# A change to a kernel

A Trainium2 kernel in raw Bass for eight cores. Each change is traced through the code before it is run; then its result is given, and at the end why.

## The inputs

From the reference program:

~~~python
kernel_name = 'mk_seq_postln_d2_jaxref_1024_fb6f44'
~~~

The reference program's inputs, by name, type and shape, before any split over the cores:

~~~text
L0_attn_x: float32 [8, 2048, 1024]
L0_attn_W_aiv: float32 [1024, 3072]
L0_attn_decay_bias: float32 [1024]
L0_attn_W_mix: float32 [1024, 1024]
L0_attn_b_mix: float32 [1024]
L0_ffn_packed_weight: int32 [262144]
L0_ffn_weight_scale: float32 [1]
L0_ffn_bias: float32 [1024]
L1_attn_W_qkv: float32 [1024, 3072]
L1_attn_b_qkv: float32 [3072]
L1_attn_W_out: float32 [1024, 1024]
L1_attn_b_out: float32 [1024]
L1_attn_rel_emb_k: float32 [129, 64]
L1_attn_rel_emb_v: float32 [129, 64]
L1_ffn_wqkv: float32 [2, 1024, 1536]
L1_ffn_q_scale: float32 [2, 64]
L1_ffn_k_scale: float32 [2, 64]
L1_ffn_wo: float32 [2, 512, 1024]
L1_ffn_ln_g: float32 [2, 1024]
L1_ffn_ln_b: float32 [2, 1024]
L1_ffn_w1: float32 [2, 1024, 5460]
L1_ffn_b1: float32 [2, 5460]
L1_ffn_w2: float32 [2, 2730, 1024]
L1_ffn_b2: float32 [2, 1024]
~~~

## The kernel

This version passes the check below. Parts that the changes do not touch are left out, as marked.

~~~python
import math
import numpy as np
from contextlib import ExitStack
import concourse.bass as bass
import concourse.mybir as mybir
from concourse.alu_op_type import AluOpType as OP
F32 = mybir.dt.float32
BF16 = mybir.dt.bfloat16
I32 = mybir.dt.int32
AF = mybir.ActivationFunctionType
AX = mybir.AxisListType
D = 1024
T = 2048
NDT = D // 128
NTT = T // 128
# ... lines 16 to 27 left out
class Ctx:
# ... lines 29 to 31 left out
        self.dram = {}
        self.stage_sems = []
    def sem(self, name):
        s = self.nc.alloc_semaphore(name)
        self.stage_sems.append(s)
        return s
# ... lines 38 to 41 left out
    def keep(self, name, shape, dt=F32):
        return self.es.enter_context(self.nc.sbuf_tensor(name, list(shape), dt))
    def local(self, es, name, shape, dt=F32):
        return es.enter_context(self.nc.sbuf_tensor(name, list(shape), dt))
def stage_scan(c):
    nc, dram = c.nc, c.dram
    xt, xb, hb, pm, pb = c.xt, c.xb, c.hb, c.pm, c.pb
# ... lines 49 to 75 left out
    with ExitStack() as es:
# ... lines 77 to 89 left out
        with nc.Block() as block:
            @block.sync
            def _(q):
                q.dma_start(out=c.identf[:], in_=dram["c_id_f32"]).then_inc(id_in, 16)
                for i in range(NTT):
                    q.dma_start(out=xt[i], in_=dram["x"][128 * i:128 * (i + 1), :]).then_inc(x_in[i], 16)
# ... lines 96 to 124 left out
            def _(q):
                q.wait_ge(id_in, 16)
                for i in range(NTT):
                    q.wait_ge(x_in[i], 16)
                    for half in range(2):
# ... lines 130 to 135 left out
                        for k in range(4):
                            j = half * 4 + k
                            t = q.transpose(pm[:, bank * 512 + 128 * k:bank * 512 + 128 * (k + 1)],
                                            xt[i][:, 128 * j:128 * (j + 1)], c.identf[:])
# ... lines 140 to 159 left out
            def _(q):
# ... lines 161 to 165 left out
                for i in range(NTT):
                    q.wait_ge(x_tr, 2 * i + 1)
                    q.activation(out=wide(c.XB[:, 0:4 * T])[:, :, 128 * i:128 * (i + 1)],
                                 in_=wide(pm[:, 512 * (2 * i % 4):512 * (2 * i % 4 + 1)], 128), func=AF.Copy).then_inc(xa_ev)
                def exps(j):
                    q.wait_ge(l_sum, j + 1)
                    q.activation(out=A[j % 3], in_=B[j % 3], func=AF.Relu, bias=c.cmisc[:, 3:4])
                    q.drain()
                    q.activation(out=A[j % 3], in_=A[j % 3], func=AF.Exp, scale=-1.0, bias=c.cmisc[:, 3:4]).then_inc(inv_out)
# ... lines 175 to 177 left out
                for j in range(NDT):
# ... lines 179 to 182 left out
                    for nb in range(NB):
                        t = q.activation(out=a[:, blk(nb)], in_=psum_of(j, "a")[:, blk(nb)], func=AF.Sigmoid, bias=c.dbc[:, j:j + 1])
# ... lines 185 to 194 left out
                    q.activation(out=b, in_=b, func=AF.Sqrt, scale=-1.0, bias=c.cmisc[:, 0:1]).then_inc(a_root)
# ... lines 196 to 201 left out
            def _(q):
# ... lines 203 to 205 left out
                def signal(j):
                    q.wait_ge(i_sig, j + 1)
                    q.wait_ge(v_mm, j + 1)
                    q.tensor_tensor(out=C[j % 3], in0=psum_of(j, "v")[:, 0:T], in1=C[j % 3], op=OP.mult).then_inc(iv_out)
                    q.wait_ge(a_root, j + 1)
                    q.drain()
                    q.scalar_tensor_tensor(out=C[j % 3], in0=B[j % 3], scalar=1e-4, in1=C[j % 3], op0=OP.max, op1=OP.mult).then_inc(s_done)
                def run_decay(j):
                    q.wait_ge(a_ln, j + 1)
                    q.drain()
                    q.tensor_tensor_scan(out=B[j % 3], data0=mask[:], data1=A[j % 3], initial=0.0, op0=OP.mult, op1=OP.add).then_inc(l_sum)
                def states(j):
# ... lines 218 to 220 left out
                    q.tensor_tensor(out=cs, in0=A[j % 3], in1=cs, op=OP.mult).then_inc(w_done)
                    q.drain()
                    q.tensor_tensor_scan(out=cs, data0=mask[:], data1=cs, initial=0.0, op0=OP.mult, op1=OP.add)
# ... lines 224 to 227 left out
                    q.tensor_tensor(out=g3, in0=starts(cd, 63), in1=starts(cs, 63), op=OP.mult)
                    q.tensor_tensor_scan(out=G2[:], data0=G1[:], data1=G1[:], initial=1.0, op0=OP.mult, op1=OP.bypass)
# ... lines 230 to 234 left out
                    q.tensor_tensor(out=G3[:], in0=G3[:], in1=G1[:], op=OP.mult)
# ... lines 236 to 238 left out
                    q.tensor_tensor(out=G2[:], in0=G2[:], in1=G3[:], op=OP.mult)
# ... lines 240 to 245 left out
                    q.tensor_tensor(out=hb[j], in0=cs, in1=cd, op=OP.mult).then_inc(h_done)
# ... lines 247 to 259 left out
                for i in range(NTT):
                    bank = (2 * i + 1) % 4
                    q.wait_ge(x_tr, 2 * i + 2)
                    q.tensor_copy(out=wide(c.XB[:, 4 * T:8 * T])[:, :, 128 * i:128 * (i + 1)],
                                  in_=wide(pm[:, 512 * bank:512 * (bank + 1)], 128)).then_inc(xv_ev)
# ... lines 265 to 285 left out
def wide(ap2d, w=T):
    return ap2d.rearrange("p (d t) -> p d t", t=w)
def row_stats(q, st, src, k):
    q.bn_stats(out=st[:, 6 * k:6 * k + 6], in_=src)
def row_moments(q, st, mv, sc):
# ... lines 291 to 293 left out
    return q.tensor_scalar(out=sc[:, 2:3], in0=mv[:, 0:1], scalar1=-1.0, scalar2=None, op0=OP.mult)
def row_rates(q, c, mv, sc):
    q.activation(out=sc[:, 3:4], in_=mv[:, 1:2], func=AF.Ln, bias=c.cmisc[:, 1:2])
    q.drain()
    q.activation(out=sc[:, 0:1], in_=sc[:, 3:4], func=AF.Exp, scale=-0.5)
    q.drain()
    q.activation(out=sc[:, 1:2], in_=sc[:, 2:3], func=AF.Identity, scale=sc[:, 0:1])
    q.drain()
def stage_mid(c):
    nc, dram = c.nc, c.dram
    xt, hb, pm, pb = c.xt, c.hb, c.pm, c.pb
    ld = c.sem("m_ld")
# ... lines 306 to 319 left out
    xh_ok = c.sem("m_xh")
    xT_in = [c.sem(f"m_xtin{k}") for k in range(3)]
    with ExitStack() as es:
        loc = lambda n, s, d=F32: c.local(es, "m_" + n, s, d)
# ... lines 324 to 338 left out
        xh = [loc(f"xh{k}", (128, D), BF16) for k in range(3)]
        pA = [pm[:, 0:1024], pm[:, 1024:2048]]
        pF = [pb[:, 0:1024], pb[:, 1024:2048]]
        with nc.Block() as block:
            @block.sync
            def _(q):
                def turn_k(t):
# ... lines 346 to 348 left out
                    q.dma_start_transpose(out=wide(kT[t % 2][:], 128), in_=kq[t % 2][:]).then_inc(kT_in[t % 2], 16)
                def turn_x(t):
                    q.wait_ge(xh_ok, t + 1)
                    q.dma_start_transpose(out=wide(c.XB[:])[:, :, 128 * t:128 * (t + 1)], in_=xh[t % 3][:]).then_inc(xT_in[t % 3], 16)
                q.dma_start(out=wsc[:], in_=bass.AP(dram["wscale"].tensor, 0, [[0, 128], [1, 1]])).then_inc(ld, 16)
                for t in range(2):
                    q.dma_start(out=xt[t], in_=dram["x"][128 * t:128 * (t + 1), :]).then_inc(x_in[t], 16)
                q.dma_start(out=fbB[:], in_=bass.AP(dram["fbias"].tensor, 0, [[0, 128], [1, D]])).then_inc(ld, 16)
                for t in range(2, NTT):
                    q.dma_start(out=xt[t], in_=dram["x"][128 * t:128 * (t + 1), :]).then_inc(x_in[t], 16)
                for i in range(2, NTT + 6):
# ... lines 360 to 363 left out
                    if i - 6 >= 8:
                        q.wait_ge(y2, i - 5)
                        q.dma_start(out=bass.AP(dram["sc_xspill"].tensor, ((i - 14) // 2) * 128 * T + (i % 2) * D, [[T, 128], [1, D]]),
                                    in_=xt[i - 6]).then_inc(c.x_part, 16)
# ... lines 368 to 397 left out
            def _(q):
                def first(t):
                    x = xt[t]
# ... lines 401 to 409 left out
                def peaks(t):
# ... lines 411 to 414 left out
                    q.tensor_reduce(out=a[:, 0:1].rearrange("p (a o) -> p a o", a=1), in_=xt[t].rearrange("p (a j) -> p a j", a=1),
# ... lines 416 to 420 left out
                    q.tensor_scalar(out=dq[t % 4][:], in0=a[:, 1:2], scalar1=wsc[:, 0:1], scalar2=1.0 / 127.0, op0=OP.mult, op1=OP.mult)
                    q.drain()
                    q.tensor_scalar(out=rq[t % 2][:], in0=rq[t % 2][:], scalar1=127.0, scalar2=None, op0=OP.mult).then_inc(peak)
                def second(t):
                    q.wait_ge(f_mm, t + 1)
                    q.wait_ge(b_add, t + 1)
                    q.scalar_tensor_tensor(out=xt[t], in0=pF[t % 2], scalar=dq[t % 4][:, 0:1], in1=xt[t], op0=OP.mult, op1=OP.add).then_inc(r2)
                def second_scale(t):
                    x = xt[t]
# ... lines 430 to 437 left out
                q.wait_ge(ld, 32)
# ... lines 439 to 448 left out
            def _(q):
                def norm1(t):
                    q.wait_ge(s1, t + 1)
                    row_rates(q, c, mv1[t % 2], sc1[t % 2])
                    q.activation(out=xt[t], in_=xt[t], func=AF.Identity, scale=sc1[t % 2][:, 0:1], bias=sc1[t % 2][:, 1:2]).then_inc(y1)
                def whole(t):
                    q.wait_ge(peak, t + 1)
                    q.activation(out=Uq[:], in_=xt[t], func=AF.Identity, scale=rq[t % 2][:, 0:1], bias=mg[:, 0:1]).then_inc(u_done)
# ... lines 457 to 459 left out
                    q.activation(out=kq[t % 2][:], in_=Uq[:], func=AF.Identity, bias=mg[:, 1:2]).then_inc(k_done)
                def norm2(t):
# ... lines 462 to 465 left out
                    q.activation(out=xh[t % 3][:], in_=xt[t], func=AF.Identity, scale=sc2[t % 2][:, 0:1], bias=sc2[t % 2][:, 1:2]).then_inc(xh_ok)
                    q.activation(out=xt[t], in_=xt[t], func=AF.Identity, scale=sc2[t % 2][:, 0:1], bias=sc2[t % 2][:, 1:2]).then_inc(y2)
# ... lines 468 to 475 left out
            def _(q):
                q.wait_ge(ld, 32)
                for t in range(NTT):
                    q.wait_ge(u_done, t + 1)
                    q.tensor_tensor(out=xt[t], in0=xt[t], in1=fbB[:], op=OP.add).then_inc(b_add)
# ... lines 481 to 486 left out
def stage_rel_setup(c, VE, tabs):
    nc, dram = c.nc, c.dram
    xb, pm, pb = c.xb, c.pm, c.pb
    ld = c.sem("r_ld")
# ... lines 491 to 502 left out
    tab = c.sem("r_tab")
# ... lines 504 to 510 left out
    with ExitStack() as es:
        loc = lambda n, s, d=BF16: c.local(es, n, s, d)
# ... lines 513 to 534 left out
        with nc.Block() as block:
            @block.sync
            def _(q):
                rk = dram["rel_emb_kT"]
                q.dma_start(out=selq[:], in_=dram["c_selq"]).then_inc(sel_in, 16)
                q.dma_start(out=bqc[:], in_=dram["b_qkvT"]).then_inc(ld, 16)
                q.dma_start(out=pkT[0:64, :], in_=rk).then_inc(ld, 16)
                q.dma_start(out=pkT[64:128, :], in_=rk).then_inc(ld, 16)
# ... lines 543 to 560 left out
            def _(q):
                q.wait_ge(sel_in, 16)
                q.wait_ge(ld, 48)
# ... lines 564 to 568 left out
            def _(q):
# ... lines 570 to 595 left out
                q.wait_ge(tab, 2)
# ... lines 597 to 601 left out
                for n in range(32):
                    tt, half = n // 2, n % 2
                    if n >= 4:
                        q.wait_ge(v_ev, n - 3)
                    for d in range(NDT):
                        t = q.matmul(pm[:, blk(n % 4)], xb[d][:, tt * 128:(tt + 1) * 128], w3[2][d][:, half * 512:(half + 1) * 512],
# ... lines 608 to 610 left out
            def _(q):
# ... lines 612 to 618 left out
                q.wait_ge(tab, 1)
                for n in range(64):
# ... lines 621 to 624 left out
                    if side == 0:
                        q.activation(out=sqb[n % 2][:], in_=pm[:, blk(nb)], func=AF.Square, bias=bq8[:, d8:d8 + 1], scale=0.125).then_inc(sq)
                    else:
                        q.activation(out=sqb[n % 2][:], in_=pm[:, blk(nb)], func=AF.Square, bias=bqc[:, 8 + d8:9 + d8]).then_inc(sq)
                        if nb == 0 and d8 >= 2:
                            q.wait_ge(out_qk[d8 % 2], 16 * (4 + 2 * (d8 // 2)))
                        q.activation(out=st1[d8 % 2][:, blk(nb)], in_=pm[:, blk(nb)], func=AF.Identity, bias=bkl[:, d8:d8 + 1]).then_inc(ev_a)
# ... lines 632 to 639 left out
            def _(q):
                q.wait_ge(ld, 48)
                q.tensor_scalar(out=bq8[:], in0=bqc[:, 0:8], scalar1=0.125, scalar2=None, op0=OP.mult)
                q.tensor_scalar(out=bkl[:], in0=bqc[:, 8:16], scalar1=pkT[:, 0:1], scalar2=None, op0=OP.add)
                q.tensor_scalar(out=bkr[:], in0=bqc[:, 8:16], scalar1=pkT[:, 128:129], scalar2=None, op0=OP.add).then_inc(tab)
                q.tensor_tensor(out=pks[:], in0=pkT[0:64, :], in1=pkT[0:64, :], op=OP.mult).then_inc(tab)
# ... lines 646 to 650 left out
                for n in range(64):
                    side, d8, nb = n // 32, (n % 32) // 4, n % 4
                    if side == 0:
# ... lines 654 to 656 left out
                        q.tensor_scalar(out=st0[d8 % 2][:, blk(nb)], in0=pm[:, blk(nb)], scalar1=0.125, scalar2=bq8[:, d8:d8 + 1],
                                        op0=OP.mult, op1=OP.add).then_inc(ev_v)
# ... lines 659 to 668 left out
                for tt in range(NTT):
                    q.tensor_copy(out=bass.AP(VE[tt], 64, [[1056, 128], [66, 16], [1, 2]]),
# ... lines 671 to 681 left out
                q.tensor_scalar(out=MQS, in0=qn, scalar1=kmx[:, 1:2], scalar2=-1.0, op0=OP.mult, op1=OP.mult).then_inc(n_fin)
# ... lines 683 to 686 left out
                for n in range(32):
                    tt, half = n // 2, n % 2
                    q.wait_ge(v_mm, n + 1)
                    q.tensor_tensor(out=bass.AP(VE[tt], 66 * 8 * half, [[1056, 128], [66, 8], [1, 64]]),
# ... lines 691 to 695 left out
def stage_rel_heads(c, VE, tabs):
    nc, dram = c.nc, c.dram
    XB, xr, hb, pm, pb = c.XB, c.xr, c.hb, c.pm, c.pb
# ... lines 699 to 732 left out
    with ExitStack() as es:
        loc = lambda n, s, d=BF16: c.local(es, n, s, d)
# ... lines 735 to 753 left out
        def a_tile(g, kt, c0, c1):
            base = 8192 * (g % 2) + 512 * kt
            return XB[:, base + c0:base + c1]
        def a_diag(g, qt0, n, shift, p0, p1):
            base = 8192 * (g % 2) + 512 * (qt0 + shift) + 128 * (qt0 % 4)
            return bass.AP(XB, p0 * 16384 + base, [[16384, p1 - p0], [640, n], [1, 128]])
        def tiles4(t, n=4, c0=0):
            return t[:, 128 * c0:128 * (c0 + n)].rearrange("p (t q) -> p t q", t=n)
        with nc.Block() as block:
# ... lines 763 to 1011 left out
            def _(q):
# ... lines 1013 to 1024 left out
                def band_out(g):
# ... lines 1026 to 1031 left out
                    q.tensor_tensor(out=a_diag(g, 4 * qb, 4, 0, 0, 128), in0=tiles4(trp),
                                    in1=bass.AP(low, 0, [[128, 128], [0, 4], [1, 128]]), op=OP.mult)
                    q.tensor_tensor(out=tiles4(Aup[g % 2]), in0=tiles4(trp),
                                    in1=bass.AP(up, 0, [[128, 128], [0, 4], [1, 128]]), op=OP.mult)
# ... lines 1036 to 1048 left out
                def invert(h):
# ... lines 1050 to 1054 left out
                    q.tensor_tensor(out=zr[:, 16:32], in0=zc[:, 16:32], in1=zr[:, 0:16], op=OP.mult).then_inc(z_rec)
                def normalise(h, k):
# ... lines 1057 to 1059 left out
                    q.tensor_tensor(out=u, in0=u, in1=zib[0:64, blk(k)], op=OP.mult)
                    q.drain()
                    t = q.scalar_tensor_tensor(out=hb[h // 2][64 * (h % 2):64 * (h % 2) + 64, blk(k)], in0=lzb[:, blk(k)], scalar=pvZ[64:128, 0:1],
                                               in1=u, op0=OP.mult, op1=OP.add)
# ... lines 1064 to 1078 left out
                        add_bias(g)
                    if g + 3 < NG:
                        qr_out(g + 3, 0)
                    if 0 <= g - 1 < NG:
                        rel_out(g - 1)
                    if 0 <= g - 2 < NG - 1:
                        values_out(g - 2)
                    if g == NG:
                        values_out(g - 1)
                    if g < NG:
                        band_out(g)
                    if g + 3 < NG:
                        qr_out(g + 3, 1)
                    if g >= 6 and g % NQB == 2 and (g - 6) // NQB < NH:
                        invert((g - 6) // NQB)
                    if g >= 8:
                        normalise((g - 8) // NQB, g % NQB)
def qk_weights(c, side, d):
    o = T * (2 * side + d // 2) + 1024 * (d % 2)
    return c.U[:, o:o + 1024]
def load_qk(q, c, L):
    for side in range(2):
        for d in range(4):
            dd = 4 * (1 - side) + d
            q.dma_start(out=qk_weights(c, side, d),
                        in_=bass.AP(c.dram["l1f_wqk"].tensor, (L * 8 + dd) * 128 * 1024, [[1024, 128], [1, 1024]])).then_inc(c.wqk_in[side], 16)
# ... lines 1105 to 1110 stand in the diff
    b_rows = c.sem("r_brows")
    mm = c.sem("r_omm")
    r_done = c.sem("r_odone")
# ... lines 1114 to 1122 stand in the diff
        bB = loc("bB", (96, D))
        part = loc("part", (96, D), BF16)
        brow = loc("brow", (96, D), BF16)
        bone = loc("bone", (96, 128), BF16)
# ... lines 1127 to 1169 stand in the diff
                for d in (6, 7):
                    q.dma_start(out=wo[d], in_=dram["W_out"][128 * d:128 * (d + 1), :]).then_inc(wo_in, 16)
                q.wait_ge(wo_in, 32)
                load_qk(q, c, 0)
                for t in range(NTT):
                    move(t)
                    spill(t)
            @block.tensor
            def _(q):
                def project(t):
                    if t >= 2:
                        q.wait_ge(r_done, t - 1)
                    for half in range(2):
                        for d in range(NDT):
                            q.matmul(pA[t % 2][:, 512 * half:512 * half + 512], hb[d][:, 128 * t:128 * (t + 1)],
                                     wo[d][:, 512 * half:512 * half + 512], start=(d == 0), stop=False)
                    if t == 0:
                        q.wait_ge(b_rows, 1)
                    for half in range(2):
                        m = q.matmul(pA[t % 2][:, 512 * half:512 * half + 512], bone[:], brow[:, 512 * half:512 * half + 512],
                                     start=False, stop=True)
                    m.then_inc(mm)
                q.wait_ge(c.wout_in, 96)
                q.wait_ge(wo_in, 32)
                for t in range(NTT):
                    project(t)
            @block.vector
            def _(q):
                def bias_rows():
                    q.memset(brow[:], 0.0)
                    q.memset(bone[:], 1.0)
                    q.wait_ge(ld, 16)
                    for k in range(3):
                        q.tensor_copy(out=part[:], in_=bB[:])
                        q.drain()
                        r = q.tensor_copy(out=brow[32 * k:32 * k + 1, :], in_=part[32 * k:32 * k + 1, :])
                        if k < 2:
                            q.tensor_tensor(out=bB[:], in0=bB[:], in1=part[:], op=OP.subtract)
                            q.drain()
                    r.then_inc(b_rows)
                def summed(t):
                    x = xt[t]
                    q.wait_ge(mm, t + 1)
                    if t == 8:
                        q.wait_ge(x_back, 64)
                    q.tensor_tensor(out=x, in0=pA[t % 2], in1=x, op=OP.add).then_inc(r_done)
                    q.drain()
                    row_stats(q, st[t % 2], x[:, 0:512], 0)
                    row_stats(q, st[t % 2], x[:, 512:1024], 1)
                    if t >= 2:
                        q.wait_ge(y_done, t - 1)
                    row_moments(q, st[t % 2], mv[t % 2], sc[t % 2]).then_inc(s_done)
                bias_rows()
                q.memset(xs[0][0:1, :], 0.0)
                for t in range(NTT):
                    summed(t)
            @block.scalar
            def _(q):
# ... lines 1228 to 1238 stand in the diff
def stage_shift(c):
    nc, xt, pm, pb = c.nc, c.xt, c.pm, c.pb
    xh_ok = [c.sem(f"s_xh{k}") for k in range(2)]
    x_tr = c.sem("s_xtr")
    lo_ev = c.sem("s_lo")
    hi_ev = c.sem("s_hi")
    with ExitStack() as es:
        xh = [c.local(es, f"s_xh{k}", (128, D), BF16) for k in range(4)]
        xlo = [pm[:, 512 * k:512 * k + 256].bitcast(BF16) for k in range(4)]
        xhi = [pb[:, 512 * k:512 * k + 256].bitcast(BF16) for k in range(4)]
        with nc.Block() as block:
            @block.gpsimd
            def _(q):
                load_qk(q, c, 1)
                for t in range(1, NTT, 2):
                    if t >= 4:
                        q.wait_ge(x_tr, t - 3)
                    q.tensor_copy(out=xh[t % 4][:], in_=xt[t]).then_inc(xh_ok[1])
            @block.tensor
            def _(q):
                for t in range(NTT):
                    q.wait_ge(xh_ok[t % 2], t // 2 + 1)
                    if t >= 4:
                        q.wait_ge(lo_ev, t - 3)
                        q.wait_ge(hi_ev, t - 3)
                    for d in range(NDT):
                        m = q.matmul((xlo, xhi)[d // 4][t % 4][:, 128 * (d % 4):128 * (d % 4 + 1)], xh[t % 4][:, 128 * d:128 * (d + 1)], c.identb[:],
# ... lines 1266 to 1268 left out
            def _(q):
                def halve(t):
                    if t >= 4:
                        q.wait_ge(x_tr, t - 3)
                    q.tensor_copy(out=xh[t % 4][:], in_=xt[t]).then_inc(xh_ok[0])
                halve(0)
                q.memset(wide(c.U[:, 4 * T:8 * T])[:, :, 0:1], 0.0)
                halve(2)
                for t in range(NTT):
                    n = 128 if t < NTT - 1 else 127
                    q.wait_ge(x_tr, t + 1)
                    q.tensor_copy(out=wide(c.U[:, 4 * T:8 * T])[:, :, 128 * t + 1:128 * t + 1 + n],
                                  in_=wide(xhi[t % 4], 128)[:, :, 0:n]).then_inc(hi_ev)
# ... lines 1282 to 1284 left out
            def _(q):
                for t in range(NTT):
                    q.wait_ge(x_tr, t + 1)
                    q.activation(out=wide(c.XB[:, 0:4 * T])[:, :, 128 * t:128 * (t + 1)],
                                 in_=wide(xlo[t % 4], 128), func=AF.Copy).then_inc(lo_ev)
def stage_rel_attention(c):
    with ExitStack() as es:
        loc = lambda n, s, d=BF16: c.local(es, n, s, d)
        VE = [loc(f"VE{t}", (128, 1056)) for t in range(NTT)]
        tabs = {"pekE": loc("pekE", (64, 256)), "Ct": loc("Ct", (128, 66)), "pvZ": loc("pvZ", (128, 1), F32),
                "zbuf": loc("zbuf", (1, 512)), "low": loc("low", (128, 128)), "up": loc("up", (128, 128))}
        stage_rel_setup(c, VE, tabs)
        c.end_of_block()
        stage_rel_heads(c, VE, tabs)
def stage_layer(c, L):
    P = f"l{L}_"
    with ExitStack() as es:
        loc = lambda n, s, d=BF16: c.local(es, P + n, s, d)
        gbc = loc("gbc", (128, NDT), F32)
        bbc = loc("bbc", (128, NDT), F32)
        b1c = loc("b1c", (128, 44), F32)
        u = [c.U[:, T * k:T * (k + 1)] for k in range(8)]
        hsh = c.xb[0:4] + u[4:8]
        wb = [loc("w1b0", (128, 2048))]
        w1_in = [c.sem(P + f"w1in{k}") for k in range(2)]
        with ExitStack() as ev:
            V = [c.R0[:, 520 * t:520 * (t + 1)] for t in range(NTT - 1)] + [c.local(ev, P + "V", (128, 520), BF16)[:]]
            stage_qkv_rotary(c, P, L, hsh, u, V, gbc, bbc, b1c, wb)
            stage_attention_out(c, P, L, V, hsh, gbc, bbc, wb, w1_in)
        wb.append(loc("w1b1", (128, 2048)))
        stage_ffn(c, P, L, hsh, b1c, wb, w1_in)
def stage_qkv_rotary(c, P, L, hsh, u, V, gbc, bbc, b1c, wb):
    nc, dram = c.nc, c.dram
    hb, pm, pb = c.hb, c.pm, c.pb
# ... lines 1319 to 1324 stand in the diff
    sq = c.sem(P + "sq")
    nsum = c.sem(P + "nsum")
    nrow = c.sem(P + "nrow")
    inv = c.sem(P + "inv")
    hilo = c.sem(P + "hilo")
    rot = c.sem(P + "rot")
    cosp = c.sem(P + "cosp")
    sinp = c.sem(P + "sinp")
    rsum = c.sem(P + "rsum")
    spread = c.sem(P + "spread")
    done = c.sem(P + "done")
    v_mm = c.sem(P + "vmm")
    v_ev = c.sem(P + "vev")
    with ExitStack() as es:
        loc = lambda n, s, d=BF16: c.local(es, P + n, s, d)
        T1 = [c.xb[4], c.xb[5]]
        T2 = [c.xb[6], c.xb[7]]
        qsc = loc("qsc", (128, 4), F32)
        rotm = loc("rotm", (128, 128))
        w2 = [[qk_weights(c, k, d) for d in range(4)] for k in range(2)]
        wv = c.R1
        rawb = [wb[0][:, 512 * k:512 * (k + 1)] for k in range(3)]
        sqb = [loc(f"sqb{k}", (128, 512)) for k in range(2)]
        t1 = [loc(f"t1_{k}", (128, 512), F32) for k in range(2)]
        t2 = [loc(f"t2_{k}", (128, 512), F32) for k in range(2)]
        nr = loc("nr", (8, 512), F32)
        ihl = [loc(f"ihl{k}", (40, 512)) for k in range(2)]
        rps = [pb[:, 0:512], pb[:, 512:1024]]
        nps = pb[0:8, 1024:1536]
        sps = pb[:, 1536:2048]
        def out_tile(n):
            return hb[(4 if n < 16 else 0) + n % 4][:, blk((n // 4) % 4)]
        with nc.Block() as block:
            @block.sync
            def _(q):
# ... lines 1360 to 1367 stand in the diff
                for half in range(2):
                    for k in range(22):
                        n, p0 = (128, 0) if k < 21 else (42, 64 * (1 - half))
                        q.dma_start(out=b1c[p0:p0 + n, 22 * half + k:22 * half + k + 1],
                                    in_=col(dram["l1f_b1"], L * 5460 + half * 2730 + 128 * k, n)).then_inc(c.lay_in, 16)
                q.wait_ge(c.lay_in, 16 * 60 * (L + 1))
            @block.gpsimd
            def _(q):
                q.dma_start(out=wv[:], in_=bass.AP(dram["l1f_wv"].tensor, L * 128 * 4096, [[4096, 128], [1, 4096]])).then_inc(wv_in, 16)
                def straight(n):
                    nb = (n // 4) % 4
                    q.wait_ge(raw, n + 1)
                    if n >= 2:
                        q.wait_ge(rsum, n - 1)
                    q.tensor_tensor(out=t1[n % 2][:], in0=rawb[n % 3], in1=T1[n // 16][:, blk(nb)], op=OP.mult).then_inc(cosp)
                def both(n):
                    q.wait_ge(cosp, n + 1)
                    q.wait_ge(sinp, n + 1)
                    q.tensor_tensor(out=out_tile(n), in0=t1[n % 2][:], in1=t2[n % 2][:], op=OP.add).then_inc(rsum)
                q.wait_ge(tab, 1)
# ... lines 1388 to 1393 stand in the diff
            def _(q):
                def rotate(n):
                    q.wait_ge(raw, n + 1)
                    if n >= 2:
                        q.wait_ge(sinp, n - 1)
                    q.matmul(rps[n % 2], rotm[:], rawb[n % 3], start=True, stop=True).then_inc(rot)
                def norm_sum(n):
                    q.wait_ge(sq, n + 1)
                    if n % 4 == 0 and n:
                        q.wait_ge(nrow, n // 4)
                    q.matmul(nps, c.selfq[:, 8 * (n % 4):8 * (n % 4) + 8], sqb[n % 2][:], start=(n % 4 == 0), stop=(n % 4 == 3)).then_inc(nsum)
                def spread_inv(m, d):
                    if d == 0:
                        q.wait_ge(hilo, m + 1)
                    if m or d:
                        q.wait_ge(done, 4 * m + d)
                    q.matmul(sps, c.sel8h[0:40, 128 * d:128 * (d + 1)], ihl[m % 2][:], start=True, stop=True).then_inc(spread)
                q.wait_ge(rot_in, 16)
                for n in range(32):
                    side, nb, d4 = n // 16, (n // 4) % 4, n % 4
                    if n % 16 == 0:
                        q.wait_ge(c.wqk_in[side], 64 * (L + 1))
                    if n >= 4:
                        q.wait_ge(sq, n - 3)
                    for d in range(NDT):
# ... lines 1419 to 1429 left out
                for tt in range(NTT):
                    if tt < 4:
                        q.wait_ge(sq, 29 + tt)
                    else:
                        q.wait_ge(v_ev, tt - 3)
                    for d in range(NDT):
                        t = q.matmul(pm[:, blk(tt % 4)], hsh[d][:, tt * 128:(tt + 1) * 128], wv[:, d * 512:(d + 1) * 512],
                                     start=(d == 0), stop=(d == NDT - 1))
                    t.then_inc(v_mm)
                    if tt < 8:
                        spread_inv((24 + tt) // 4, (24 + tt) % 4)
            @block.scalar
            def _(q):
                def invert(m):
                    q.wait_ge(nrow, m + 1)
                    q.activation(out=nr[:], in_=nr[:], func=AF.Ln, scale=65536.0)
# ... lines 1446 to 1448 left out
                    q.activation(out=nr[:], in_=nr[:], func=AF.Exp, scale=-0.5, bias=c.cmisc[0:8, 2:3]).then_inc(inv)
# ... lines 1450 to 1461 left out
                for tt in range(NTT):
                    q.wait_ge(v_mm, tt + 1)
                    q.activation(out=V[tt].rearrange("p (h e) -> p h e", e=65)[:, :, 0:64],
                                 in_=pm[:, blk(tt % 4)].rearrange("p (h e) -> p h e", e=64), func=AF.Copy).then_inc(v_ev)
            @block.vector
            def _(q):
                def clip(m):
                    q.wait_ge(nsum, 4 * m + 4)
                    if m:
                        q.wait_ge(inv, m)
                    q.tensor_scalar(out=nr[:], in0=nps, scalar1=1e-24, scalar2=None, op0=OP.max).then_inc(nrow)
                def split(m):
                    q.wait_ge(inv, m + 1)
                    if m >= 2:
                        q.wait_ge(spread, 4 * (m - 1))
                    q.tensor_copy(out=ihl[m % 2][0:8, :], in_=nr[:])
                    q.drain()
                    q.tensor_tensor(out=ihl[m % 2][32:40, :], in0=nr[:], in1=ihl[m % 2][0:8, :], op=OP.subtract).then_inc(hilo)
                def turn(n):
                    nb = (n // 4) % 4
                    q.wait_ge(rot, n + 1)
                    if n >= 2:
                        q.wait_ge(rsum, n - 1)
                    q.tensor_tensor(out=t2[n % 2][:], in0=rps[n % 2], in1=T2[n // 16][:, blk(nb)], op=OP.mult).then_inc(sinp)
                def scale(n):
# ... lines 1487 to 1511 stand in the diff
    if k < 21:
        q.dma_start(out=wb[k % 2][:, 0:16 * M], in_=bass.AP(c.dram["l1f_w1"].tensor, base, [[16 * M, 128], [1, 16 * M]])).then_inc(w1_in[k % 2], 16)
    else:
        w = wb[k % 2][:, 0:8 * 106].rearrange("p (d m) -> p d m", m=106)
        for half in range(2):
            q.dma_start(out=w[:, :, 64 * half:64 * half + M],
                        in_=bass.AP(c.dram["l1f_w1"].tensor, base + 8 * M * half, [[16 * M, 128], [M, 8], [1, M]])).then_inc(w1_in[k % 2], 16)
def stage_attention_out(c, P, L, V, hsh, gbc, bbc, wb, w1_in):
    nc, dram = c.nc, c.dram
    XB, U, xt, hb, pm, pb = c.XB, c.U, c.xt, c.hb, c.pm, c.pb
    identb = c.identb
    NS = NTT * LH3
    END = NS + 64
    NPB, NPT, NSB, LAG = 4, 6, 3, 6
    FIRST = (142, 146, 150)
    sc_mm = c.sem(P + "asc")
    sc_min = c.sem(P + "amin")
    p_exp = c.sem(P + "aexp")
    pt_in = [c.sem(P + f"apt{k}") for k in range(NPT)]
    p_tr = c.sem(P + "aptr")
    pt_a = c.sem(P + "apta")
    av = c.sem(P + "aav")
    o_ev = c.sem(P + "aoev")
    o_in = [c.sem(P + f"aoin{k}") for k in range(2)]
    wo_in = c.sem(P + "woin")
# ... lines 1537 to 1543 left out
    def tiles(n):
        tt = n // LH3
        return list(range(max(0, tt - 4), tt + 1))
# ... lines 1547 to 1563 left out
    with ExitStack() as es:
        loc = lambda n, s, d=BF16: c.local(es, P + n, s, d)
# ... lines 1566 to 1569 left out
        PT = [U[:, 640 * k:640 * (k + 1)] for k in range(NPT)]
        sb = [U[:, 3840 + 1280 * k:3840 + 1280 * (k + 1)].bitcast(F32) for k in range(NSB)]
        ri = [loc(f"ri{k}", (128, 4), F32) for k in range(2)]
        ob = [U[:, 7680:8192], loc("ob", (128, 512))[:]]
# ... lines 1574 to 1577 left out
        sc = [small[:, 52 + 4 * k:56 + 4 * k] for k in range(2)]
# ... lines 1579 to 1583 left out
        with nc.Block() as block:
            @block.sync
            def _(q):
# ... lines 1587 to 1593 left out
                def turn_out(t):
                    q.wait_ge(o_ev, 2 * t + 2)
                    q.dma_start_transpose(out=XB[:, 4 * T:8 * T].rearrange("p (d t) -> p d t", d=4)[:, :, 128 * t:128 * (t + 1)],
                                          in_=ob[t % 2]).then_inc(o_in[t % 2], 16)
                def turn_normed(t, half):
                    q.wait_ge(n_done, 2 * t + 1 + half)
                    to = XB[:, 0:4 * T] if half == 0 else U[:, 4 * T:8 * T]
# ... lines 1601 to 1612 left out
            def _(q):
                def scores(n):
                    tt, h = n // LH3, n % LH3
# ... lines 1616 to 1619 left out
                    lq = hb[h // 2][r0:r0 + 64, 128 * tt:128 * (tt + 1)]
# ... lines 1621 to 1633 left out
                def values(n):
                    tt, h = n // LH3, n % LH3
# ... lines 1636 to 1640 left out
                    for i, kt in enumerate(ks):
                        t = q.matmul(op[half % 2][:, 65 * (h % 4):65 * (h % 4) + 65], PT[n % NPT][:, 128 * i:128 * (i + 1)],
                                     V[kt][:, 65 * h:65 * h + 65], start=(i == 0), stop=(i == len(ks) - 1))
                    t.then_inc(av)
                def project(t, half):
# ... lines 1646 to 1650 left out
                    for d in range(4):
                        m = q.matmul(wp, XB[:, T * (4 + d) + 128 * t:T * (4 + d) + 128 * (t + 1)], wo[d][:, o:o + 512],
# ... lines 1653 to 1677 left out
            def _(q):
                def least(n):
# ... lines 1680 to 1683 left out
                    q.tensor_tensor_reduce(out=sb[n % NSB][:, 0:w], in0=S[n % 2][:, 0:w], in1=cn[:, 640 - w:640], scale=1.0, scalar=1e30,
                                           op0=OP.add, op1=OP.min, accum_out=mn[:, n % 4:n % 4 + 1]).then_inc(sc_min)
                def o_norm(half):
# ... lines 1687 to 1692 left out
                    q.tensor_tensor(out=ob[(half // 2) % 2][:, 256 * (half % 2):256 * (half % 2) + 256].rearrange("p (h e) -> p h e", e=64),
                                    in0=o4[:, :, 0:64], in1=bass.AP(ri[half % 2], 0, [[4, 128], [1, 4], [0, 64]]), op=OP.mult).then_inc(o_ev)
                def summed(t, half):
                    o = 512 * (1 - half)
                    q.wait_ge(w_mm, 2 * t + half + 1)
                    q.tensor_tensor(out=xt[t][:, o:o + 512], in0=wp, in1=xt[t][:, o:o + 512], op=OP.add).then_inc(r_done)
                def scaled(t):
                    q.drain()
                    row_stats(q, st[t % 4], xt[t][:, 0:512], 0)
# ... lines 1702 to 1705 left out
                    row_moments(q, st[t % 4], mv[t % 2], sc[t % 2]).then_inc(s_done)
                def gains(t0, t1, d):
# ... lines 1708 to 1710 left out
                    m = q.tensor_scalar(out=hsh[d][:, 128 * t0:128 * t1], in0=hsh[d][:, 128 * t0:128 * t1],
                                        scalar1=gbc[:, d:d + 1], scalar2=bbc[:, d:d + 1], op0=OP.mult, op1=OP.add)
# ... lines 1713 to 1739 left out
            def _(q):
# ... lines 1741 to 1746 left out
                def expo(n):
# ... lines 1748 to 1751 left out
                    q.activation(out=Pb[n % NPB][:, 0:w], in_=sb[n % NSB][:, 0:w], func=AF.Exp, scale=-1.0,
                                 bias=mn[:, n % 4:n % 4 + 1]).then_inc(p_exp)
                def rates(t):
                    q.wait_ge(s_done, t + 1)
                    row_rates(q, c, mv[t % 2], sc[t % 2])
                    if t >= 2:
                        q.wait_ge(hn_in[t % 2], 32 * (t // 2))
                def normed(t, half):
                    src = xt[t][:, 0:512] if half == 0 else hs[t % 2][:]
                    q.activation(out=hn[t % 2][:, 512 * half:512 * (half + 1)], in_=src, func=AF.Identity,
                                 scale=sc[t % 2][:, 0:1], bias=sc[t % 2][:, 1:2]).then_inc(n_done)
# ... lines 1763 to 1773 left out
            def _(q):
# ... lines 1775 to 1777 left out
                for t in range(NTT):
# ... lines 1779 to 1783 left out
                    q.dma_start(out=hs[t % 2][1:113, :], in_=xt[t][0:112, 512:1024]).then_inc(hs_in[t % 2], 16)
                    q.dma_start(out=hs[t % 2][113:128, :], in_=xt[t][112:127, 512:1024]).then_inc(hs_in[t % 2], 16)
                    if t:
                        q.dma_start(out=hs[t % 2][0:1, :], in_=xt[t - 1][127:128, 512:1024]).then_inc(hs_in[t % 2], 16)
def stage_ffn(c, P, L, hsh, b1c, wb, w1_in):
    nc, dram = c.nc, c.dram
    xt, hb, xb, pm, pb = c.xt, c.hb, c.xb, c.pm, c.pb
# ... lines 1791 to 1805 left out
    with ExitStack() as es:
        loc = lambda n, s, d=BF16: c.local(es, P + n, s, d)
# ... lines 1808 to 1812 left out
        sc = [loc(f"fsc{k}", (128, 4), F32) for k in range(2)]
        gg = [c.U[:, T * k:T * (k + 1)] for k in range(4)] + hb + xb[4:8] + gx
# ... lines 1815 to 1818 left out
        def w2_tile(half, k):
# ... lines 1820 to 1822 left out
            a = c.XB if n < 16 else c.U
            o = 512 * n if n < 16 else 4 * T + 512 * (n - 16)
            return a[:, o:o + 512]
        with nc.Block() as block:
            @block.gpsimd
            def _(q):
# ... lines 1829 to 1834 left out
                def add_staged(t):
                    if L == 0:
                        q.tensor_tensor(out=xt[t], in0=xt[t], in1=stg, op=OP.add).then_inc(b_add)
                    else:
                        q.wait_ge(y_in, 16 * (t + 1))
                        q.tensor_tensor(out=xt[t], in0=xt[t], in1=stg, op=OP.add).then_inc(b_add)
# ... lines 1841 to 1843 left out
                for k in range(2, NHT3):
# ... lines 1845 to 1849 left out
                    elif k < 6:
                        for t in range(4 * k - 8, 4 * k - 4):
                            m = q.tensor_tensor(out=xt[t], in0=xt[t], in1=stg, op=OP.add)
# ... lines 1853 to 1863 left out
            def _(q):
                q.dma_start(out=stg, in_=bass.AP(dram["l1f_b2"].tensor, L * D, [[0, 128], [1, D]])).then_inc(b_in, 16)
                if L == 1:
# ... lines 1867 to 1869 left out
                    for t in range(NTT):
                        q.wait_ge(y_done, t + 1)
                        q.dma_start(out=dram["y"][128 * t:128 * (t + 1), :], in_=xt[t]).then_inc(y_out, 16)
# ... lines 1873 to 1921 left out
            def _(q):
                for k in range(NHT3):
# ... lines 1924 to 1927 left out
                    for nb in range(NB):
                        t = q.activation(out=gg[k][0:M, blk(nb)], in_=pm[0:M, blk(nb)], func=AF.Gelu, bias=b1c[0:M, 22 + k:23 + k])
                    t.then_inc(g_act)
                if L == 1:
                    for t in range(NTT):
                        q.wait_ge(s_done, t + 1)
                        row_rates(q, c, mv[t % 2], sc[t % 2])
                        q.activation(out=xt[t], in_=xt[t], func=AF.Identity, scale=sc[t % 2][:, 0:1], bias=sc[t % 2][:, 1:2]).then_inc(y_done)
            @block.vector
            def _(q):
                for k in range(NHT3 - 1):
# ... lines 1939 to 1941 left out
                    q.scalar_tensor_tensor(out=gg[k][0:M, 0:T], in0=pb[0:M, 0:T], scalar=b1c[0:M, k:k + 1],
                                           in1=gg[k][0:M, 0:T], op0=OP.add, op1=OP.mult).then_inc(a_out)
                k, M = NHT3 - 1, rows_of(NHT3 - 1)
                q.wait_ge(g_act, NHT3)
                q.scalar_tensor_tensor(out=gg[k][0:M, 0:T], in0=pm[64:64 + M, 0:T], scalar=b1c[64:64 + M, k:k + 1],
                                       in1=gg[k][0:M, 0:T], op0=OP.add, op1=OP.mult).then_inc(a_out)
                q.wait_ge(b_add, NTT + L)
                for n in range(NS):
                    t, half = n % NTT, n // NTT
                    x = xt[t][:, 512 * half:512 * (half + 1)]
                    q.wait_ge(o_mm, n + 1)
                    q.tensor_tensor(out=x, in0=bank[n % 8], in1=x, op=OP.add).then_inc(o_out)
                    if L == 1 and half == 1:
                        q.drain()
                        row_stats(q, st[t % 2], xt[t][:, 0:512], 0)
# ... lines 1957 to 1959 left out
                        row_moments(q, st[t % 2], mv[t % 2], sc[t % 2]).then_inc(s_done)
# ... lines 1961 to 1969 left out
def _mk_b3_consts():
# ... lines 1971 to 1980 left out
    scale = np.concatenate([sh, sh], axis=1)
    cosq = (np.cos(freqs) * scale).T.astype(np.float32)
    sinq = (np.sin(freqs) * scale).T.astype(np.float32)
    cosk = (np.cos(freqs) / scale).T.astype(np.float32)
    sink = (np.sin(freqs) / scale).T.astype(np.float32)
# ... lines 1986 to 2014 left out
def build_program():
# ... lines 2016 to 2018 left out
    with es:
# ... lines 2020 to 2094 left out
        c.xt = [c.X[:, D * t:D * (t + 1)] for t in range(NTT)]
        c.xr = [c.X[:, T * j:T * (j + 1)] for j in range(NDT)]
        c.XB = c.keep("xb", (128, NDT * T), BF16)
        c.xb = [c.XB[:, T * j:T * (j + 1)] for j in range(NDT)]
# ... lines 2099 to 2112 left out
        c.pm = es.enter_context(nc.psum_tensor("pm", [128, T], F32))
        c.pb = es.enter_context(nc.psum_tensor("pb", [128, T], F32))
# ... lines 2115 to 2124 left out
        with ExitStack() as er:
# ... lines 2126 to 2138 left out
            c.U = c.local(er, "u", (128, NDT * T), BF16)
# ... lines 2140 to 2196 left out
~~~

## The check

Each version is built for the chip and then run in the instruction-level simulator with its race detector on. The run must end, and the outputs must be finite and agree with the reference within bounds. A version can fail by a data race, a semaphore race, a deadlock, NaN or inf, wrong values, a read of memory that it has not written, or a refusal by the build. The simulator fills memory that was never written with NaN and refuses most reads of bytes that still belong to an earlier tile.

## Change 1, to the kernel above

~~~diff
--- before.py
+++ after.py
@@ -1105,6 +1105,7 @@
 def stage_rel_out(c):
     nc, dram = c.nc, c.dram
     xt, hb, pm = c.xt, c.hb, c.pm
+    NX = 6
     x_back = c.sem("r_xback")
     ld = c.sem("r_old")
     wo_in = c.sem("r_woin")
@@ -1114,9 +1115,9 @@
     s_done = c.sem("r_os")
     xh_ok = c.sem("r_oxh")
     y_done = c.sem("r_oy")
-    xs_in = [c.sem(f"r_oxs{k}") for k in range(3)]
-    lo_in = [c.sem(f"r_olo{k}") for k in range(4)]
-    hi_in = [c.sem(f"r_ohi{k}") for k in range(3)]
+    xs_in = [c.sem(f"r_oxs{k}") for k in range(NX)]
+    lo_in = [c.sem(f"r_olo{k}") for k in range(NX)]
+    hi_in = [c.sem(f"r_ohi{k}") for k in range(NX)]
     with ExitStack() as es:
         loc = lambda n, s, d=F32: c.local(es, "ro_" + n, s, d)
         wo = [out_weights(c, d) for d in range(NDT)]
@@ -1127,43 +1128,42 @@
         st = [loc(f"st{k}", (128, 12)) for k in range(2)]
         mv = [loc(f"mv{k}", (128, 2)) for k in range(2)]
         sc = [loc(f"sc{k}", (128, 4)) for k in range(2)]
-        xh = [loc(f"xh{k}", (128, D), BF16) for k in range(4)]
-        xs = [loc(f"xs{k}", (128, 512), BF16) for k in range(3)]
+        xh = [loc(f"xh{k}", (128, D), BF16) for k in range(NX)]
+        xs = [c.XB[:, 4 * T + 512 * k:4 * T + 512 * (k + 1)] for k in range(NX)]
         pA = [pm[:, 0:1024], pm[:, 1024:2048]]
         def moves(t):
-            return 48 * (t // 3 + 1) - (16 if t % 3 == 0 else 0)
+            return 48 * (t // NX + 1) - (16 if t % NX == 0 else 0)
         with nc.Block() as block:
             @block.sync
             def _(q):
                 def turn_lo(t):
                     q.wait_ge(xh_ok, t + 1)
-                    q.dma_start_transpose(out=wide(c.XB[:, 0:4 * T])[:, :, 128 * t:128 * (t + 1)], in_=xh[t % 4][:, 0:512]).then_inc(lo_in[t % 4], 16)
+                    q.dma_start_transpose(out=wide(c.XB[:, 0:4 * T])[:, :, 128 * t:128 * (t + 1)], in_=xh[t % NX][:, 0:512]).then_inc(lo_in[t % NX], 16)
                 def turn_hi(t):
-                    q.wait_ge(xs_in[t % 3], moves(t))
-                    q.dma_start_transpose(out=wide(c.U[:, 4 * T:8 * T])[:, :, 128 * t:128 * (t + 1)], in_=xs[t % 3][:]).then_inc(hi_in[t % 3], 16)
+                    q.wait_ge(xs_in[t % NX], moves(t))
+                    q.dma_start_transpose(out=wide(c.U[:, 4 * T:8 * T])[:, :, 128 * t:128 * (t + 1)], in_=xs[t % NX][:]).then_inc(hi_in[t % NX], 16)
                 q.dma_start(out=bB[:], in_=bass.AP(dram["b_out"].tensor, 0, [[0, 96], [1, D]])).then_inc(ld, 16)
                 q.wait_ge(wo_in, 32)
                 for j in range(4):
                     q.dma_start(out=c.xr[4 + j], in_=bass.AP(dram["sc_xspill"].tensor, j * 128 * T, [[T, 128], [1, T]])).then_inc(x_back, 16)
-                for i in range(NTT + 2):
+                for i in range(NTT + 3):
                     if i < NTT:
                         turn_lo(i)
-                    if i >= 2:
-                        turn_hi(i - 2)
-                for k in range(4):
-                    q.wait_ge(lo_in[k], 16 * (NTT // 4))
-                for k in range(3):
-                    q.wait_ge(hi_in[k], 16 * ((NTT - k + 2) // 3))
+                    if i >= 3:
+                        turn_hi(i - 3)
+                for k in range(NX):
+                    q.wait_ge(lo_in[k], 16 * ((NTT - k + NX - 1) // NX))
+                    q.wait_ge(hi_in[k], 16 * ((NTT - k + NX - 1) // NX))
             @block.gpsimd
             def _(q):
                 def move(t):
                     q.wait_ge(xh_ok, t + 1)
-                    if t >= 3:
-                        q.wait_ge(hi_in[t % 3], 16 * (t // 3))
-                    q.dma_start(out=xs[t % 3][1:113, :], in_=xh[t % 4][0:112, 512:1024]).then_inc(xs_in[t % 3], 16)
-                    q.dma_start(out=xs[t % 3][113:128, :], in_=xh[t % 4][112:127, 512:1024]).then_inc(xs_in[t % 3], 16)
+                    if t >= NX:
+                        q.wait_ge(hi_in[t % NX], 16 * (t // NX))
+                    q.dma_start(out=xs[t % NX][1:113, :], in_=xh[t % NX][0:112, 512:1024]).then_inc(xs_in[t % NX], 16)
+                    q.dma_start(out=xs[t % NX][113:128, :], in_=xh[t % NX][112:127, 512:1024]).then_inc(xs_in[t % NX], 16)
                     if t:
-                        q.dma_start(out=xs[t % 3][0:1, :], in_=xh[(t - 1) % 4][127:128, 512:1024]).then_inc(xs_in[t % 3], 16)
+                        q.dma_start(out=xs[t % NX][0:1, :], in_=xh[(t - 1) % NX][127:128, 512:1024]).then_inc(xs_in[t % NX], 16)
                 def spill(t):
                     q.wait_ge(y_done, t + 1)
                     q.dma_start(out=bass.AP(dram["sc_y"].tensor, t * 128 * D, [[D, 128], [1, D]]), in_=xt[t]).then_inc(c.x_spill, 16)
@@ -1228,11 +1228,11 @@
                 def norm(t):
                     q.wait_ge(s_done, t + 1)
                     row_rates(q, c, mv[t % 2], sc[t % 2])
-                    if t >= 4:
-                        q.wait_ge(lo_in[t % 4], 16 * (t // 4))
-                        q.wait_ge(xs_in[(t - 4) % 3], moves(t - 4))
-                        q.wait_ge(xs_in[(t - 3) % 3], moves(t - 3))
-                    q.activation(out=xh[t % 4][:], in_=xt[t], func=AF.Identity, scale=sc[t % 2][:, 0:1], bias=sc[t % 2][:, 1:2]).then_inc(xh_ok)
+                    if t >= NX:
+                        q.wait_ge(lo_in[t % NX], 16 * (t // NX))
+                        q.wait_ge(xs_in[(t - NX) % NX], moves(t - NX))
+                        q.wait_ge(xs_in[(t - NX + 1) % NX], moves(t - NX + 1))
+                    q.activation(out=xh[t % NX][:], in_=xt[t], func=AF.Identity, scale=sc[t % 2][:, 0:1], bias=sc[t % 2][:, 1:2]).then_inc(xh_ok)
                     q.activation(out=xt[t], in_=xt[t], func=AF.Identity, scale=sc[t % 2][:, 0:1], bias=sc[t % 2][:, 1:2]).then_inc(y_done)
                 for t in range(NTT):
                     norm(t)
@@ -1319,6 +1319,7 @@
     ld = c.sem(P + "ld")
     rot_in = c.sem(P + "rotin")
     tab = c.sem(P + "tab")
+    tab_in = [c.sem(P + f"tabin{k}") for k in range(2)]
     wv_in = c.sem(P + "wvin")
     mm = c.sem(P + "mm")
     raw = c.sem(P + "raw")
@@ -1360,8 +1361,8 @@
                 q.dma_start(out=qsc[:], in_=dram["l1f_qk"][128 * L:128 * (L + 1), :]).then_inc(ld, 16)
                 q.dma_start(out=rotm[:], in_=dram["c_rot"]).then_inc(rot_in, 16)
                 for k, (a, b) in enumerate((("c_cosk", "c_sink"), ("c_cosq", "c_sinq"))):
-                    q.dma_start(out=T1[k], in_=dram[a]).then_inc(ld, 16)
-                    q.dma_start(out=T2[k], in_=dram[b]).then_inc(ld, 16)
+                    q.dma_start(out=T1[k], in_=dram[a]).then_inc(tab_in[k], 16)
+                    q.dma_start(out=T2[k], in_=dram[b]).then_inc(tab_in[k], 16)
                 for j in range(NDT):
                     q.dma_start(out=gbc[:, j:j + 1], in_=col(dram["l1f_lng"], L * D + 128 * j)).then_inc(c.lay_in, 16)
                     q.dma_start(out=bbc[:, j:j + 1], in_=col(dram["l1f_lnb"], L * D + 128 * j)).then_inc(c.lay_in, 16)
@@ -1388,6 +1389,8 @@
                 for n in range(34):
                     if n >= 2:
                         both(n - 2)
+                    if n == 16:
+                        q.wait_ge(tab, 2)
                     if n < 32:
                         straight(n)
             @block.tensor
@@ -1487,25 +1490,29 @@
                     q.wait_ge(spread, n + 1)
                     q.wait_ge(rsum, n + 1)
                     q.tensor_tensor(out=out_tile(n), in0=out_tile(n), in1=sps, op=OP.mult).then_inc(done)
-                q.wait_ge(ld, 80)
-                for k, f in ((0, 1.0), (1, -8.0)):
+                def table(k, f):
+                    q.wait_ge(tab_in[k], 32)
                     q.tensor_scalar(out=T1[k], in0=T1[k], scalar1=qsc[:, 2 * k:2 * k + 1], scalar2=f, op0=OP.mult, op1=OP.mult)
-                    t = q.tensor_scalar(out=T2[k], in0=T2[k], scalar1=qsc[:, 2 * k + 1:2 * k + 2], scalar2=f, op0=OP.mult, op1=OP.mult)
-                t.then_inc(tab)
-                for tt in range(NTT):
-                    q.memset(V[tt].rearrange("p (h e) -> p h e", e=65)[:, :, 64:65], 1.0)
+                    q.tensor_scalar(out=T2[k], in0=T2[k], scalar1=qsc[:, 2 * k + 1:2 * k + 2], scalar2=f, op0=OP.mult, op1=OP.mult).then_inc(tab)
                 for k in range(2):
                     q.memset(ihl[k][:], 0.0)
+                q.wait_ge(ld, 16)
+                table(0, 1.0)
                 q.drain()
                 for n in range(1, 40):
-                    if n >= 8 and n % 4 == 0:
-                        split((n - 8) // 4)
+                    if 7 <= n < 39 and n % 4 == 3:
+                        split((n - 7) // 4)
                     if n >= 8:
                         scale(n - 8)
                     if n < 33:
                         turn(n - 1)
                         if n % 4 == 0:
                             clip(n // 4 - 1)
+                    if n == 10:
+                        table(1, -8.0)
+                        for tt in range(NTT):
+                            q.memset(V[tt].rearrange("p (h e) -> p h e", e=65)[:, :, 64:65], 1.0)
+                        q.drain()
 def load_w1(q, c, L, k, wb, w1_in):
     M = 128 if k < 21 else 42
     base = L * D * 5460 + k * 128 * 2048
~~~

### Trace

1. The hunks, in the diff's order.
 - `stage_rel_out` gets `NX = 6`. The arrays `xs_in`, `lo_in`, `hi_in` become six long each, from 3, 4 and 3.
 - `xh` grows from four to six buffers. `xs` moves from three local tiles to six slices of `c.XB` beginning at 4T. `moves` uses NX.
 - The sync queue's `turn_lo` and `turn_hi` index modulo 6, `turn_hi` lags by three, and the final waits change.
 - The gpsimd `move` indexes modulo 6, and the scalar `norm` reuses `xh` after six trips.
 - `stage_qkv_rotary` gets `tab_in[0..1]` for the table loads. Gpsimd waits `tab` 2 at n = 16.
 - The vector queue builds table 1 and the V ones at n = 10, and `split` moves from n%4 == 0 to n%4 == 3.

2. `moves` in numbers. Slot 0 holds t = 0, 6, 12. Trip 0 has two DMAs, since `if t:` skips the third, giving 32; t = 6 brings 80 and t = 12 brings 128. The formula gives 48-16, 96-16, 144-16: 32, 80, 128. Slot 1 gives 48, 96, 144; slot 3 ends at 144 for t = 15; slots 4 and 5 end at 96. Every count agrees.

3. Final waits: (16-k+5)//6 is 3, 3, 3, 3, 2, 2 for k = 0..5. Slot 3 holds 3, 9, 15 and slot 4 holds 4, 10, so both arrays are awaited in full. `range(NTT + 3)` reaches i = 18, which issues `turn_hi(15)`.

4. Can `xh` be overwritten while it is read? At t = 6 `norm` waits `lo_in[0]` 16, the transpose of xh[0]; `xs_in[0]` 32, the two moves of t = 0; and `xs_in[1]` 48, which includes move(1)'s row 127 read from xh[0]. At t = 15 the waits are `lo_in[3]` 32, `xs_in[3]` 96 (t = 9) and `xs_in[4]` 96 (t = 10). Those are all the readers of xh[3] from trip 9.

5. Can `xs` be overwritten before its transpose has read it? move(6) waits `hi_in[0]` 16 and move(15) waits `hi_in[3]` 32; each is the full total of the earlier transposes on that slot. Could later increments help a wait? turn_hi(6) needs move(6) first, and move(6) needs xh_ok 7, which follows norm(6)'s waits. The Trainium skill's DMA page warns against two in-flight DMAs sharing a semaphore; here every wait takes the full total of everything issued on the slot.

6. Does the ring deadlock? norm(6) needs lo(0) and moves 0 and 1, which need only xh_ok 2. move(6) needs hi(0), issued at i = 3 after turn_lo(3), which needs xh_ok 4. norm reaches six without waiting. The cycle does not form.

7. The new home of `xs`: XB elements 8192 to 11263, inside xb[4] and xb[5]. `turn_lo` writes XB[0:8192], `turn_hi` writes U[8192:16384], and `load_qk` writes U[0:8192]. The vector memset of `xs[0][0:1, :]` supplies row 0 for t = 0 and precedes summed(0), whose s_done leads to norm(0), xh_ok, move(0) and turn_hi(0). Rows 1 to 127 come from the two moves. Every byte is written before the transpose. Operands are bf16, 128 partitions by 512, and the source slices are 1024 bytes apart.

8. Does anything else live there in this block? `wo = out_weights(c, d)` has its body left out. U is being overwritten at both halves and XB[0:4T] by the transposes, so the weights lie elsewhere; six are awaited by `c.wout_in`, which this block's printed DMAs do not raise, so they were loaded earlier, and the heads stage uses all of XB through `a_tile` (8192 * (g % 2)). Those six are therefore unlikely to be in XB. For wo[6] and wo[7] the deciding line is not printed. No printed line conflicts.

9. The following owners: `stage_qkv_rotary` loads T1 into xb[4] and xb[5] in a later block, after sync has waited all `hi_in`. Shift writes only XB[0:4T] and U[4T:8T]. Space: xh adds 4096 bytes and xs frees 3072, so 1024 bytes more per partition in this stage. Eight more semaphores are small against the 256 on the core, of which some are reserved.

10. Table 0: `ld` now counts only qsc, 16, and `tab_in[0]` counts T1[0] and T2[0], 32. Vector waits both, scales, raises `tab` to 1, then drains before turn(0) reads T2[0]. Gpsimd waits `tab` 1 before straight(0) reads T1[0]. No printed wait on `ld` asks for more than 16.

11. Table 1: the first readers are turn(16), at vector n = 17, and straight(16), at gpsimd n = 16. Vector writes at n = 10 and drains; gpsimd waits `tab` 2 just before straight(16). T1[1] is written before T2[1] on the same in-order queue, whose inc follows. Both `tab` increments come from vector in order, so neither wait is ambiguous. Vector at n = 10 has passed turn(9) and needs nothing from gpsimd's trip 16.

12. V ones: columns 64 of each 65 are written at n = 10. Scalar writes columns 0:64 much later, after v_mm, and the bytes are disjoint. R0 has no other printed user in this block.

13. `split` indices: n = 7, 11, ..., 35 give m = 0..7; n = 39 is excluded. Was nr still protected? split(m) reads at 4m+7 and clip(m+1) writes at 4m+8, behind scale(4m), which waits spread 4m+1; the PE matmul that raises it has waited hilo m+1. split(0) waits inv 1, after clip(0) at n = 4.

14. Can the earlier split hang? At n = 4m+7 vector has sinp = 4m+6 and done = 4m-1. PE's printed tail runs spread index 24+tt, a lag of eight. If the main loop keeps it, index 4m waits hilo m+1 at PE trip 4m+8, so scalar had to reach invert(m) with PE no further than that. rotate(4m+7) wants sinp 4m+6 and spread 4m-1 wants done 4m-1: both met. For m = 0: rotate(7) wants 6, and 6 is there. For m = 7 at n = 35: clip(7) ran at 32, and spread(27) wants done 27, which scale(26) gave. Scalar's loop lines are left out, but no printed wait closes a cycle.

15. ihl reuse: split(m) waits spread 4(m-1). At m = 2 (n = 15) that is 4, available since scales up to 6 have run. The memsets of ihl precede the drain.

16. Weighing: the riskiest new access is `xs` in XB from 4T; `hi_in` and `xs_in` close its reuse, while the placement of wo[6] and wo[7] is not visible. The second is the earlier split, which the counts support. No fault follows from the printed lines, so the forecast is a pass.

Verdict before the run: it passes the check (chance of passing: 80 in 100).

### Result

The version passed the check. It also gave the right result on a Trainium2 chip.

## Why change 1 passed

A near version deadlocked:

~~~text
DeadlockException: Deadlock detected!
simulate(): machine quiescent with 5 timeline(s) still parked — deadlock:
  Core 0: DVE is stuck at I-17832 (EventSemaphore, just before kernel.py:1480): l0_inv (Sem123) is 8 and must be >= 9. Everything found on this core that adds to it has run; ACT I-17522 (Activation, kernel.py:1452) is the last in program order.
  Core 0: ACT is stuck at I-17846 (EventSemaphore, just before kernel.py:1759): barrier_Pool_Activation_PE_DVE_SP_release (Sem97) is 0 and must be >= 1. PL I-17855 (EventSemaphore, just before kernel.py:1783) would add 4, but comes 1 instruction after I-17854, where PL is stuck; 7 more instructions would add to it.
[cut]
~~~

From that version to this one:

~~~diff
--- before.py
+++ after.py
@@ -1501,5 +1501,5 @@
                 q.drain()
                 for n in range(1, 40):
-                    if n >= 7 and n % 4 == 3:
+                    if 7 <= n < 39 and n % 4 == 3:
                         split((n - 7) // 4)
                     if n >= 8:
~~~

The easiest place to break was the shifted schedule of `split` on the vector queue. The call moved from `n % 4 == 0` to `n % 4 == 3`, one trip earlier, while the loop stayed `for n in range(1, 40)`. The residue 3 occurs at 7, 11, ..., 35 and also at 39. The bound `7 <= n < 39` keeps the eight calls m = 0 to 7. The old residue gave 8, 12, ..., 36, which is also eight calls, because 40 lies outside the range.

The near version had only `n >= 7`. At n = 39 it calls `split(8)`, which begins with `q.wait_ge(inv, 9)`. `clip` runs at n = 4, 8, ..., 32, so `nrow` reaches 8, and `inv` ends at 8. The message says exactly this: DVE is stuck because `l0_inv` is 8 and must be >= 9, and everything that adds to it has run. The ACT entry is at a barrier release and looks like a consequence of the parked DVE. That link is likely, as the message is cut.

The rule comes from the code and the message: a wait above a semaphore's final total never ends.

The eight valid early calls close no cycle. For m = 1 to 6, before `split(m)` the vector queue has raised `sinp` to 4m+6 and `done` to 4m-1, which are the values that `rotate(4m+7)` and spread index 4m-1 need. At m = 0 `sinp` is 6 and `done` is 0, and there is no earlier spread. At m = 7 `sinp` is at its final 32, `done` is 27, and there is no `rotate(35)`.

The trace in hindsight. The forecast was right. Step 13 decided it with "n = 39 is excluded"; step 15 recounts correctly. Step 14's "sinp = 4m+6 and done = 4m-1" is stated for every m, but it fails for `done` at m = 0 (0) and for `sinp` at m = 7 (32, since `turn` ends at n = 32). Its conclusion is unaffected.

Step 6 is false in "norm reaches six without waiting": every `norm` waits `s_done` t+1. It is also false in "which need only xh_ok 2": the gpsimd moves stand behind `q.wait_ge(wo_in, 32)` too. The ring still closes.

Step 9 is false in "Shift writes only XB[0:4T] and U[4T:8T]": its gpsimd queue also runs `load_qk(q, c, 1)`, which writes U[0:4T]. That does not touch `xs`. Its "Eight more semaphores" counts `stage_rel_out` alone, 3+2+3 = 8; `tab_in` adds two more per call of `stage_qkv_rotary`.

Step 8 inferred that six of the weights are not in XB and left wo[6] and wo[7] open, and step 14 rested on left-out PE and scalar loop lines. The pass settles both doubts for the simulator, and the correct chip run agrees.

To carry over. When a periodic call in a software-pipelined loop moves to another residue, list its first and last trips and compare the call count with the final total of the semaphore it waits on.
